# A change to a kernel

A Trainium2 kernel in Tile for eight cores. Each change is traced through the code before it is run; then its result is given, and at the end why.

## The inputs

From the reference program:

~~~python
kernel_name = 'mk_macaron_d1_jaxref_r8_55cd96'
~~~

The reference program's inputs, by name, type and shape, before any split over the cores:

~~~text
L0_attn_x: bfloat16 [8, 512, 128]
L0_attn_w_qkv: bfloat16 [3072, 128]
L0_attn_w_fproj: bfloat16 [64, 32]
L0_attn_b_fproj: bfloat16 [64]
L0_attn_w_out: bfloat16 [128, 1024]
L0_attn_b_out: bfloat16 [128]
L0_ffn_gate_w: bfloat16 [8, 128]
L0_ffn_we_gate: bfloat16 [8, 128, 128]
L0_ffn_we_up: bfloat16 [8, 128, 128]
L0_ffn_we_down: bfloat16 [8, 128, 128]
L0_ffn_ws_gate: bfloat16 [256, 128]
L0_ffn_ws_up: bfloat16 [256, 128]
L0_ffn_ws_down: bfloat16 [128, 256]
~~~

## The kernel

This version passes the check below.

~~~python
import math
from contextlib import ExitStack
import numpy as np
import concourse.bass as bass
import concourse.tile as tile
from concourse import mybir
FP32 = mybir.dt.float32
BF16 = mybir.dt.bfloat16
FP16 = mybir.dt.float16
ACT = mybir.ActivationFunctionType
ALU = mybir.AluOpType
AX = mybir.AxisListType
ENG = mybir.EngineType
T = 4
H = 16
E = 8
CAP = math.ceil(1.25 * 4096 * 2 / 8)
def input_shard_spec():
    eight = ("core_a", "core_b", "hbm")
    return {
        "L0_attn_x": (eight, None, None),
        "L0_attn_w_qkv": (eight, None),
        "L0_attn_w_out": (None, eight),
    }
def _tables():
    n, d = 512, 64
    freqs = np.float32(10000.0) ** (-np.arange(0, d, 2, dtype=np.float32) / np.float32(d))
    pos = np.arange(n, dtype=np.float32)
    ang = (pos[:, None] * freqs).astype(np.float32)
    sin = np.repeat(np.sin(ang), 2, axis=-1)
    cos = np.repeat(np.cos(ang), 2, axis=-1)
    ff = np.arange(1, 17, dtype=np.float32)
    pf = (pos[:, None] * ff).astype(np.float32)
    four = np.concatenate([np.sin(pf), np.cos(pf)], axis=-1)
    perm = np.array([4 * (j % 128) + j // 128 for j in range(n)])
    cosT = np.tile(cos[perm].T, (2, 1))
    sinT = np.tile(sin[perm].T, (2, 1))
    fourT = np.concatenate([four[perm].T, np.ones((1, n))], axis=0)
    return cosT.astype(np.float16), sinT.astype(np.float16), fourT.astype(np.float16)
def kernel(tc, ins, outs):
    nc = tc.nc
    out = outs[0]
    import ml_dtypes
    x = ins["L0_attn_x"]
    groups = [list(range(8))]
    cosT, sinT, fourT = _tables()
    ident_np = np.eye(128)
    cst_np = np.concatenate([ident_np, np.ones((128, 128))], axis=1).astype(ml_dtypes.bfloat16)
    tri_np = np.concatenate([np.triu(np.ones((128, 128)), 1), ident_np, np.ones((128, 128))], axis=1)
    lt_np = np.zeros((64, 128), np.float16)
    for c in range(8):
        lt_np[8 * c : 8 * c + c] = 1.0
    cst_d = nc.inline_tensor(cst_np, "cst")
    tri_d = nc.inline_tensor(tri_np.astype(np.float16), "tri")
    id32_d = nc.inline_tensor(ident_np.astype(np.float32), "id32")
    rope_d = nc.inline_tensor(np.concatenate([cosT, sinT], axis=1), "rope")
    four_d = nc.inline_tensor(fourT, "four")
    lt_d = nc.inline_tensor(lt_np, "ltm")
    pid = nc.sync.partition_id()
    with ExitStack() as st:
        cp = st.enter_context(tc.tile_pool(name="const", bufs=1))
        wp = st.enter_context(tc.tile_pool(name="work", bufs=2))
        ps = st.enter_context(tc.tile_pool(name="ps", bufs=2, space=bass.MemoryType.PSUM))
        st.enter_context(
            tc.manual_schedule(engines={ENG.PE, ENG.Activation, ENG.DVE, ENG.Pool, ENG.SP})
        )
        def bankA(shape, dt=FP32, name="a"):
            return ps.tile(shape, dt, tag="A", name=name)
        def bankB(shape, dt=FP32, name="b"):
            return ps.tile(shape, dt, tag="B", name=name)
        def bankC(shape, dt=FP32, name="c"):
            return ps.tile(shape, dt, tag="C", name=name)
        mm = nc.tensor.matmul
        warm = cp.tile([128, 512], BF16, name="warm")
        nc.gpsimd.memset(warm[:], 0.0)
        xb = cp.tile([128, T, 128], BF16, name="xb")
        nc.sync.dma_start(out=xb[:], in_=x[0, :, :].rearrange("(p t) d -> p t d", t=T))
        gw = cp.tile([8, 128], BF16, name="gw")
        nc.scalar.dma_start(out=gw[:], in_=ins["L0_ffn_gate_w"][:, :])
        nc.scalar.preload_act_table_set("natural_log_exp_and_others")
        cst = cp.tile([128, 256], BF16, name="cst_sb")
        nc.sync.dma_start(out=cst[:], in_=cst_d[:, :])
        ident, ones = cst[:, 0:128], cst[:, 128:256]
        def load_rows(name, n, eng):
            t = cp.tile([128, n, 128], BF16, name="raw_" + name)
            src = ins["L0_ffn_" + name]
            ap = src[:, :] if len(src.shape) == 2 else src[:, :, :].rearrange("e i h -> (e i) h")
            eng.dma_start(out=t[:], in_=ap.rearrange("(p n) h -> p n h", n=n))
            return t
        r_wsg = load_rows("ws_gate", 2, nc.sync)
        r_wsu = load_rows("ws_up", 2, nc.scalar)
        r_weg = load_rows("we_gate", 8, nc.sync)
        id32 = cp.tile([128, 128], FP32, name="id32_sb")
        nc.scalar.dma_start(out=id32[:], in_=id32_d[:, :])
        r_weu = load_rows("we_up", 8, nc.sync)
        r_qkv = cp.tile([128, 3, 128], BF16, name="raw_qkv")
        nc.sync.dma_start(out=r_qkv[:], in_=ins["L0_attn_w_qkv"][:, :].rearrange("(n p) h -> p n h", p=128))
        r_wo = cp.tile([128, 128], BF16, name="raw_wo")
        nc.sync.dma_start(out=r_wo[:], in_=ins["L0_attn_w_out"][:, :])
        r_wed = load_rows("we_down", 8, nc.sync)
        tri = cp.tile([128, 384], FP16, name="tri_sb")
        nc.sync.dma_start(out=tri[:], in_=tri_d[:, :])
        tris, ident16, ones16 = (tri[:, i * 128 : (i + 1) * 128] for i in range(3))
        r_wsd = cp.tile([128, 256], BF16, name="raw_wsd")
        nc.sync.dma_start(out=r_wsd[:], in_=ins["L0_ffn_ws_down"][:, :])
        ltc = cp.tile([8, 128], FP16, name="ltc")
        nc.sync.dma_start(out=ltc[:], in_=lt_d[bass.ds(pid * 8, 8), :])
        rope = cp.tile([128, 1024], FP16, name="rope_sb")
        nc.sync.dma_start(out=rope[:], in_=rope_d[:, :])
        four = cp.tile([33, 512], FP16, name="four_sb")
        nc.sync.dma_start(out=four[:], in_=four_d[:, :])
        wf = cp.tile([128, 33], BF16, name="wf")
        for k in range(2):
            nc.sync.dma_start(out=wf[k * 64 : (k + 1) * 64, 0:32], in_=ins["L0_attn_w_fproj"][:, :])
            nc.sync.dma_start(out=wf[k * 64 : (k + 1) * 64, 32:33], in_=ins["L0_attn_b_fproj"][:].unsqueeze(1))
        bo = cp.tile([1, 128], BF16, name="bo")
        nc.sync.dma_start(out=bo[:], in_=ins["L0_attn_b_out"][:].unsqueeze(0))
        V = cp.tile([128, T, H, 65], BF16, name="V")
        nc.gpsimd.memset(V[:, :, :, 64:65], 1.0)
        eps = cp.tile([128, 1], FP32, name="eps")
        nc.gpsimd.memset(eps[:], 1e-5)
        def pe_warm(n):
            pw = bankB([128, 512], name="pw")
            for _ in range(n):
                mm(pw[:], warm[:, 0:128], warm[:], start=True, stop=True)
        def rsqrt(dst, var):
            n = var.shape[-1]
            ve = wp.tile([128, n], FP32, tag="ve%d" % n, bufs=4, name="ve")
            nc.scalar.activation(ve[:], var, ACT.Ln, bias=eps[:])
            nc.scalar.activation(dst, ve[:], ACT.Exp, scale=-0.5)
        class LnRouter:
            def __init__(self, srcs, name):
                self.srcs = srcs
                mv = self.mv = wp.tile([128, T, 2], FP32, tag="mv", name="mv")
                s6 = wp.tile([128, T, 6], FP32, tag="s6r", name="s6r")
                for t in range(T):
                    nc.vector.bn_stats(s6[:, t, :], srcs[t])
                for t in range(T):
                    nc.vector.bn_aggr(mv[:, t, :], s6[:, t, :])
                self.rstd = wp.tile([128, T], FP32, tag="rstd", name="rstd")
                rsqrt(self.rstd[:], mv[:, :, 1])
                self.xn = [wp.tile([128, 128], FP32, tag="xn%d" % t, name="xn") for t in range(T)]
                self.x16 = cp.tile([128, 512], FP16, name="x16_" + name)
                self.xlo = cp.tile([128, 512], FP16, name="xlo_" + name)
                self.pt = {}
            def bias(self):
                self.nb = wp.tile([128, T], FP32, tag="nb", name="nb")
                nc.vector.scalar_tensor_tensor(self.nb[:], self.mv[:, :, 0], -1.0, self.rstd[:], ALU.mult, ALU.mult)
            def norm(self, t, act=False):
                if act:
                    nc.scalar.activation(
                        self.xn[t][:], self.srcs[t], ACT.Identity, scale=self.rstd[:, t : t + 1], bias=self.nb[:, t : t + 1]
                    )
                else:
                    nc.vector.tensor_scalar(
                        self.xn[t][:], self.srcs[t], self.mv[:, t, 0:1], self.rstd[:, t : t + 1], ALU.subtract, ALU.mult
                    )
            def turn(self, k):
                pt = self.pt[k] = bankC([128, 2, 128], name="ptx")
                for j in range(2):
                    nc.tensor.transpose(pt[:, j, :], self.xn[2 * k + j][:], id32[:])
            def high(self, k, act=False):
                sl = slice(k * 256, (k + 1) * 256)
                flat = self.pt[k][:].rearrange("p t d -> p (t d)")
                (nc.scalar.copy if act else nc.vector.tensor_copy)(self.x16[:, sl], flat)
            def low(self, k):
                sl = slice(k * 256, (k + 1) * 256)
                flat = self.pt[k][:].rearrange("p t d -> p (t d)")
                nc.vector.tensor_tensor(self.xlo[:, sl], flat, self.x16[:, sl], ALU.subtract)
        class W:
            pass
        w = W()
        class Router:
            def __init__(self, x16, xlo, name):
                self.name = name
                pl = self.pl = bankC([128, T, 8], name="pl")
                for t in range(T):
                    sl = slice(t * 128, (t + 1) * 128)
                    mm(pl[:, t, :], x16[:, sl], w.gate[:], start=True, stop=False)
                    mm(pl[:, t, :], xlo[:, sl], w.gate[:], start=False, stop=True)
            def choose(self):
                lg = self.lg = wp.tile([128, T, 8], FP32, tag="lg", name="lg")
                nc.vector.tensor_copy(lg[:], self.pl[:])
                mx = self.mx = wp.tile([128, T, 8], FP32, tag="mx", name="mx")
                for t in range(T):
                    nc.vector.max(mx[:, t, :], lg[:, t, :])
                mask = self.mask = wp.tile([128, T, 8], FP16, tag="mask", name="mask")
                nc.vector.tensor_tensor(mask[:], lg[:], mx[:, :, 1:2].to_broadcast([128, T, 8]), ALU.is_ge)
                pre = self.pre = wp.tile([128, T + 1, 8], FP16, tag="pre", name="pre")
                with nc.allow_low_precision("small integers"):
                    nc.vector.reduce_sum(pre[:, T, :], mask[:].rearrange("p t e -> p e t"), axis=AX.X)
                nc.gpsimd.memset(pre[:, 0, :], 0.0)
            def count(self):
                self.pc = bankC([1, 8], name="pc")
                mm(self.pc[:], ones16[:, 0:1], self.pre[:, T, :], start=True, stop=True)
            def share(self):
                mine = cp.tile([1, 8], FP16, name="mine_" + self.name)
                nc.vector.tensor_copy(mine[:], self.pc[:])
                every = self.every = cp.tile([8, 8], FP16, name="every_" + self.name)
                with tc.collective(replica_groups=groups, shared_outs=[every[:]], sems=1) as cc:
                    (recv,) = cc.sems
                    cc.remote_dma_broadcast_einops(every[:], mine[:], remote_sem=recv, repeat="R p f -> S (R p) f")
                    cc.wait_inc(recv, 16, acquire=[every[:]])
            def prefix(self):
                for t in range(T - 1):
                    nc.gpsimd.tensor_tensor(self.pre[:, t + 1, :], self.pre[:, t, :], self.mask[:, t, :], ALU.add)
            def weights(self):
                s12 = wp.tile([128, T, 1], FP32, tag="s12", name="s12")
                nc.vector.tensor_tensor(s12[:], self.mx[:, :, 0:1], self.mx[:, :, 1:2], ALU.add)
                z = wp.tile([128, T, 8], FP32, tag="z", name="z")
                nc.vector.scalar_tensor_tensor(
                    z[:], self.lg[:], 2.0, s12[:].to_broadcast([128, T, 8]), ALU.mult, ALU.subtract
                )
                th = self.th = wp.tile([128, T, 8], FP32, tag="th", name="th")
                nc.scalar.activation(th[:], z[:], ACT.Tanh, scale=0.5)
            def weights2(self):
                w2 = wp.tile([128, T, 8], FP32, tag="w2", name="w2")
                nc.gpsimd.tensor_scalar(w2[:], self.th[:], 0.5, 0.5, ALU.mult, ALU.add)
                self.comb = wp.tile([128, T, 8], FP32, tag="comb", name="comb")
                nc.gpsimd.tensor_tensor(self.comb[:], w2[:], self.mask[:], ALU.mult)
            def positions(self):
                pp = self.pp = bankC([128, T, 8], name="pp")
                bc = lambda a, n: a.unsqueeze(1).to_broadcast([n, T, 8])
                mm(pp[:], tris, bc(self.pre[:, T, :], 128), start=True, stop=False)
                mm(pp[:], ident16, self.pre[:, 0:T, :], start=False, stop=False)
                mm(pp[:], ltc[:], bc(self.every[:], 8), start=False, stop=True)
                self.ck = wp.tile([128, T, 8], FP32, tag="ck", name="ck")
                nc.vector.scalar_tensor_tensor(self.ck[:], pp[:], float(CAP), self.comb[:], ALU.is_lt, ALU.mult)
        gl = {}
        def glu_mm(j, x16):
            if j < 4 or j % 2 == 0:
                gu = bankA([128, 2, 512], name="gu")
                pg, pu = gu[:, 0, :], gu[:, 1, :]
            else:
                pg, pu = bankB([128, 512], name="pg")[:], bankC([128, 512], name="pu")[:]
            wg = w.sg[:, j, :] if j < 2 else w.eg[:, j - 2, :]
            wu = w.su[:, j, :] if j < 2 else w.eu[:, j - 2, :]
            mm(pg, wg, x16[:], start=True, stop=True)
            mm(pu, wu, x16[:], start=True, stop=True)
            gl[j] = (pg, pu)
        def glu_silu(j, pool=False):
            pg, pu = gl[j]
            sg = wp.tile([128, 512], FP16, tag="sg", bufs=4, name="sg")
            nc.scalar.activation(sg[:], pg, ACT.Silu)
            if pool:
                u = wp.tile([128, 512], FP16, tag="u", name="u")
                nc.scalar.copy(u[:], pu)
                pu = u[:]
            gl[j] = (sg, pu)
        def glu_h(j, hs, pool=False):
            sg, pu = gl[j]
            h = wp.tile([128, 512], FP16, tag="h%d" % j, bufs=1, name="h")
            (nc.gpsimd if pool else nc.vector).tensor_tensor(h[:], pu, sg[:], ALU.mult)
            hs[j] = h
        def glu(j, x16, hs, pool=False):
            glu_mm(j, x16)
            glu_silu(j, pool)
            glu_h(j, hs, pool)
        def down_mm(t, hs):
            sl = slice(t * 128, (t + 1) * 128)
            eo = bankA([128, 8, 128], name="eo")
            for e in range(8):
                mm(eo[:, e, :], hs[2 + e][:, sl], w.ed[:, e, :], start=True, stop=True)
            return eo
        def down_scale(t, eo, ck, act):
            sc = [wp.tile([128, 4, 128], FP16, tag="sc%d" % k, name="sc") for k in range(2)]
            for k in range(2):
                if k == 1 and act:
                    for e in range(4):
                        nc.scalar.mul(sc[1][:, e, :], eo[:, 4 + e, :], ck[:, t, 4 + e : 5 + e])
                else:
                    sl = slice(4 * k, 4 * k + 4)
                    nc.vector.tensor_tensor(
                        sc[k][:], eo[:, sl, :], ck[:, t, sl].unsqueeze(2).to_broadcast([128, 4, 128]), ALU.mult
                    )
            return sc
        def down_shared(t, hs, resid):
            sl = slice(t * 128, (t + 1) * 128)
            py = bankC([128, 128], name="py")
            for j in range(2):
                mm(py[:], hs[j][:, sl], w.sd[:, j, :], start=(j == 0), stop=False)
            if resid is not None:
                mm(py[:], ident, resid, start=False, stop=False)
            return py
        def down_acc(py, sc):
            for e in range(8):
                mm(py[:], ident, sc[e // 4][:, e % 4, :], start=False, stop=(e == 7))
        pe_warm(7)
        pg = bankC([128, 8], BF16, name="pg")
        nc.tensor.transpose(pg[:], gw[:], ident[0:8, 0:8])
        w.gate = cp.tile([128, 8], BF16, name="T_gate")
        w.sg = cp.tile([128, 2, 128], BF16, name="T_sg")
        w.su = cp.tile([128, 2, 128], BF16, name="T_su")
        w.sd = cp.tile([128, 2, 128], BF16, name="T_sd")
        w.eg = cp.tile([128, 8, 128], BF16, name="T_eg")
        w.eu = cp.tile([128, 8, 128], BF16, name="T_eu")
        w.ed = cp.tile([128, 8, 128], BF16, name="T_ed")
        def t_shared():
            pt = bankB([128, 4, 128], BF16, name="pt")
            for j in range(2):
                nc.tensor.transpose(pt[:, j, :], r_wsg[:, j, :], ident)
            for j in range(2):
                nc.tensor.transpose(pt[:, 2 + j, :], r_wsu[:, j, :], ident)
            return pt
        def t_expert(raw, dst):
            pt = bankB([128, 8, 128], BF16, name="pt")
            for j in range(8):
                nc.tensor.transpose(pt[:, j, :], raw[:, j, :], ident)
            dv = dst[:].rearrange("h e (q j) -> h j e q", j=8)
            sv = pt[:].rearrange("h j (e q) -> h j e q", q=16)
            return [(dv[:, :, 4 * k : 4 * k + 4, :], sv[:, :, 4 * k : 4 * k + 4, :]) for k in range(2)]
        def t_down():
            pt = bankB([128, 8, 128], BF16, name="pt")
            for j in range(8):
                nc.tensor.transpose(pt[:, j, :], r_wed[:, j, :], ident)
            dv = w.ed[:].rearrange("m e (q j) -> m j e q", j=8)
            sv = pt[:].rearrange("m j (e q) -> m j e q", q=16)
            nc.scalar.mul(dv, sv, 0.5)
        def t_down_shared():
            pt = bankB([128, 2, 128], BF16, name="pt")
            for j in range(2):
                nc.tensor.transpose(pt[:, j, :], r_wsd[:].rearrange("p (q j) -> p j q", j=2)[:, j, :], ident)
            nc.vector.tensor_scalar(w.sd[:], pt[:], 0.5, None, ALU.mult)
        wmine = cp.tile([128, 6, 128], BF16, name="wmine")
        womine = cp.tile([128, 128], BF16, name="womine")
        wall = cp.tile([128, 8, 6, 128], BF16, name="wall")
        wo = cp.tile([128, 8, 128], BF16, name="wo")
        def t_attn():
            pt = bankB([128, 4, 128], BF16, name="pt")
            for j in range(3):
                nc.tensor.transpose(pt[:, j, :], r_qkv[:, j, :], ident)
            nc.tensor.transpose(pt[:, 3, :], r_wo[:], ident)
            nc.vector.tensor_copy(wmine[:, 0:3, :], pt[:, 0:3, :])
            nc.vector.tensor_copy(womine[:], pt[:, 3, :])
            rv = wmine[:, 3:6, :].rearrange("p c (h i) -> p c h i", h=2)
            sv = wmine[:, 0:3, :].rearrange("p c (h i two) -> p c h i two", h=2, two=2)
            nc.gpsimd.tensor_scalar(rv[:, :, :, 0:32], sv[:, :, :, :, 1], -1.0, 0.0, ALU.mult, ALU.add)
            nc.gpsimd.tensor_copy(rv[:, :, :, 32:64], sv[:, :, :, :, 0])
        def share_attn():
            with tc.collective(replica_groups=groups, shared_outs=[wall[:]], sems=1) as cc:
                (recv,) = cc.sems
                cc.remote_dma_broadcast_einops(
                    wall[:].rearrange("p r c d -> p r (c d)"), wmine[:].rearrange("p c d -> p (c d)"),
                    remote_sem=recv, repeat="R p f -> S p R f",
                )
                cc.wait_inc(recv, 16, acquire=[wall[:]])
        def share_wo():
            with tc.collective(replica_groups=groups, shared_outs=[wo[:]], sems=1) as cc:
                (recv,) = cc.sems
                cc.remote_dma_broadcast_einops(wo[:], womine[:], remote_sem=recv, repeat="R p f -> S p R f")
                cc.wait_inc(recv, 16, acquire=[wo[:]])
        def block(g):
            return wall[:, g // 3, g % 3, :]
        def rblock(g):
            return wall[:, g // 3, 3 + g % 3, :]
        pts = t_shared()
        l0 = LnRouter([xb[:, t, :] for t in range(T)], "f1")
        nc.scalar.copy(w.gate[:], pg[:])
        nc.scalar.preload_act_table(ACT.Silu)
        l0.norm(0)
        l0.norm(1)
        nc.vector.tensor_copy(w.sg[:], pts[:, 0:2, :])
        nc.vector.tensor_copy(w.su[:], pts[:, 2:4, :])
        l0.norm(2)
        l0.norm(3)
        l0.turn(0)
        l0.turn(1)
        l0.high(0)
        l0.high(1, True)
        l0.low(0)
        l0.low(1)
        x16, xlo = l0.x16, l0.xlo
        eg = t_expert(r_weg, w.eg)
        nc.scalar.copy(*eg[0])
        hs = {}
        glu_mm(0, x16)
        eu = t_expert(r_weu, w.eu)
        nc.vector.tensor_copy(*eu[0])
        r1 = Router(x16, xlo, "f1")
        glu_mm(1, x16)
        glu_silu(0)
        r1.choose()
        r1.count()
        glu_silu(1)
        nc.scalar.copy(*eg[1])
        glu_h(0, hs)
        r1.share()
        glu_mm(2, x16)
        glu_silu(2)
        glu_h(1, hs)
        nc.vector.tensor_copy(*eu[1])
        glu_mm(3, x16)
        glu_silu(3)
        glu_h(2, hs)
        t_attn()
        share_attn()
        glu_mm(4, x16)
        glu_silu(4, True)
        glu_h(3, hs)
        r1.weights()
        glu_h(4, hs, True)
        glu_mm(5, x16)
        glu_silu(5)
        glu_h(5, hs)
        t_down()
        r1.prefix()
        r1.weights2()
        glu_mm(6, x16)
        glu_silu(6)
        glu_h(6, hs)
        t_down_shared()
        share_wo()
        glu_mm(7, x16)
        glu_silu(7, True)
        glu_h(7, hs, True)
        r1.positions()
        glu_mm(8, x16)
        glu_silu(8)
        glu_h(8, hs)
        pf = bankB([33, 128], BF16, name="pf")
        nc.tensor.transpose(pf[:], wf[:], ident)
        wfT = cp.tile([33, 128], BF16, name="wfT")
        nc.scalar.copy(wfT[:], pf[:])
        glu_mm(9, x16)
        glu_silu(9)
        glu_h(9, hs)
        nc.scalar.preload_act_table_set("natural_log_exp_and_others")
        fenc = cp.tile([128, 512], FP16, name="fenc")
        x1 = cp.tile([128, T, 128], FP32, name="x1")
        xa = cp.tile([128, T, 128], FP16, name="xa")
        xaT = cp.tile([128, 512], FP16, name="xaT")
        mv1 = cp.tile([128, T, 2], FP32, name="mv1")
        rstd1 = cp.tile([128, T], FP32, name="rstd1")
        def ln1_a(t, py):
            nc.scalar.copy(x1[:, t, :], py[:])
            s6 = wp.tile([128, 6], FP32, tag="s6", bufs=4, name="s6")
            nc.vector.bn_stats(s6[:], x1[:, t, :])
            nc.vector.bn_aggr(mv1[:, t, :], s6[:])
        def ln1_b(t, n):
            rsqrt(rstd1[:, t : t + n], mv1[:, t : t + n, 1])
            for k in range(t, t + n):
                nc.vector.tensor_scalar(
                    xa[:, k, :], x1[:, k, :], mv1[:, k, 0:1], rstd1[:, k : k + 1], ALU.subtract, ALU.mult
                )
        def ln1_c(t):
            pt = bankB([128, 128], FP16, name="ptn")
            nc.tensor.transpose(pt[:], xa[:, t, :], ident16)
            nc.scalar.copy(xaT[:, t * 128 : (t + 1) * 128], pt[:])
        pvs = {}
        def proj_v(t):
            pv = pvs[t] = bankA([128, 2, 512], name="pv")
            for k in range(2):
                for b in range(4):
                    mm(pv[:, k, b * 128 : (b + 1) * 128], xaT[:, t * 128 : (t + 1) * 128], block(16 + 4 * k + b), start=True, stop=True)
        def copy_v(t):
            nc.scalar.copy(V[:, t, :, 0:64], pvs[t][:].rearrange("p k (h d) -> p (k h) d", d=64))
        ck = r1.ck
        eo0 = down_mm(0, hs)
        eo1 = down_mm(1, hs)
        sc0 = down_scale(0, eo0, ck, False)
        py0 = down_shared(0, hs, xb[:, 0, :])
        down_acc(py0, sc0)
        sc1 = down_scale(1, eo1, ck, True)
        eo2 = down_mm(2, hs)
        py1 = down_shared(1, hs, xb[:, 1, :])
        down_acc(py1, sc1)
        sc2 = down_scale(2, eo2, ck, False)
        ln1_a(0, py0)
        eo3 = down_mm(3, hs)
        py2 = down_shared(2, hs, xb[:, 2, :])
        down_acc(py2, sc2)
        ln1_a(1, py1)
        sc3 = down_scale(3, eo3, ck, True)
        ln1_b(0, 2)
        ln1_a(2, py2)
        ln1_c(0)
        ln1_c(1)
        ln1_b(2, 1)
        py3 = down_shared(3, hs, xb[:, 3, :])
        down_acc(py3, sc3)
        ln1_a(3, py3)
        ln1_b(3, 1)
        proj_v(0)
        pfe = bankC([128, 512], name="pfe")
        mm(pfe[:], wfT[:], four[:], start=True, stop=True)
        ln1_c(2)
        ln1_c(3)
        nc.vector.tensor_copy(fenc[:], pfe[:])
        attnT = cp.tile([128, 8, 512], FP16, name="attnT")
        recs = cp.tile([128, H, T], FP32, name="recs")
        rot = {}
        def proj_mm(c, which):
            g = c + (8 if which == 0 else 0)
            p1 = bankB([128, 512], name="p1")
            mm(p1[:], block(g), xaT[:], start=True, stop=True)
            p2 = bankB([128, 512], name="p2")
            mm(p2[:], rblock(g), xaT[:], start=True, stop=True)
            return p1, p2
        def rope_mul(p, k):
            t = wp.tile([128, 512], FP16, tag="t%d" % k, bufs=3, name="t")
            nc.vector.tensor_tensor(t[:], p[k][:], rope[:, 512 * k : 512 * k + 512], ALU.mult)
            return t
        def proj(c, which):
            p = proj_mm(c, which)
            return rope_mul(p, 0), rope_mul(p, 1)
        def rope_f(tt, eng):
            t1f = wp.tile([128, 512], FP16, tag="t1f", bufs=3, name="t1f")
            eng.tensor_tensor(t1f[:], tt[0][:], fenc[:], ALU.add)
            return t1f, tt[1]
        def rope_add(c, which, tt, eng):
            r = wp.tile([128, 512], FP16, tag="r%d" % which, bufs=3, name="r")
            eng.tensor_tensor(r[:], tt[0][:], tt[1][:], ALU.add)
            rot[c, which] = r
        Ps = {}
        def scores(c, kt):
            S = bankA([128, 2, 512], name="S")
            kr, qr = rot[c, 0], rot[c, 1]
            for h2 in range(2):
                rows = slice(h2 * 64, (h2 + 1) * 64)
                mm(S[:, h2, :], kr[rows, kt * 128 : (kt + 1) * 128], qr[rows, :], start=True, stop=True)
            if kt == 0:
                Ps[c] = wp.tile([128, T, 2, 512], BF16, tag="P", name="P")
            return S
        def expo(c, kt, S):
            nc.scalar.activation(Ps[c][:, kt, :, :], S[:], ACT.Exp, scale=0.125)
        aos = {}
        pos = {}
        def pv(c, h2, kts=range(T)):
            hh = 2 * c + h2
            if 0 in kts:
                pos[c, h2] = bankC([128, T, 65], name="po")
            po = pos[c, h2]
            for kt in kts:
                for qt in range(T):
                    mm(
                        po[:, qt, :], Ps[c][:, kt, h2, qt * 128 : (qt + 1) * 128], V[:, kt, hh, :],
                        start=(kt == 0 and qt == 0), stop=(kt == T - 1), skip_group_check=True,
                    )
        def recip(c, h2):
            nc.vector.reciprocal(recs[:, 2 * c + h2, :], pos[c, h2][:, :, 64])
        def norm(c, h2):
            if h2 == 0:
                aos[c] = wp.tile([128, T, 128], FP16, tag="ao", name="ao")
            nc.vector.tensor_tensor(
                aos[c][:, :, h2 * 64 : (h2 + 1) * 64], pos[c, h2][:, :, 0:64],
                recs[:, 2 * c + h2, :].unsqueeze(2).to_broadcast([128, T, 64]), ALU.mult,
            )
        backs = {}
        def back_T(c):
            pt = (bankC if c < 6 else bankA)([128, T, 128], FP16, name="pt")
            for t in range(T):
                nc.tensor.transpose(pt[:, t, :], aos[c][:, t, :], ident16)
            backs[c] = pt
        def back_copy(c):
            nc.vector.tensor_copy(attnT[:, c, :], backs[c][:].rearrange("p t d -> p (t d)"))
        pyo = []
        def oproj(k, stop=False):
            for t in range(T):
                mm(
                    pyo[t // 2][:, t % 2, :], attnT[:, k, t * 128 : (t + 1) * 128], wo[:, k, :],
                    start=False, stop=stop, skip_group_check=True,
                )
        tk = proj(0, 0)
        copy_v(0)
        tk = rope_f(tk, nc.gpsimd)
        proj_v(1)
        copy_v(1)
        tq = proj(0, 1)
        rope_add(0, 0, tk, nc.vector)
        tq = rope_f(tq, nc.vector)
        rope_add(0, 1, tq, nc.vector)
        proj_v(2)
        copy_v(2)
        tk = proj(1, 0)
        proj_v(3)
        copy_v(3)
        S = scores(0, 0)
        tk = rope_f(tk, nc.gpsimd)
        rope_add(1, 0, tk, nc.gpsimd)
        for c in range(8):
            expo(c, 0, S)
            S = scores(c, 1)
            expo(c, 1, S)
            if c == 0:
                tq = proj(1, 1)
                tq = rope_f(tq, nc.gpsimd)
            else:
                if c > 1:
                    back_T(c - 2)
                pv(c - 1, 0)
                recip(c - 1, 0)
                if c > 1:
                    back_copy(c - 2)
                norm(c - 1, 0)
            if c == 7:
                pyo.extend(bankB([128, 2, 128], name="pyo") for _ in range(2))
                for t in range(T):
                    mm(pyo[t // 2][:, t % 2, :], id32[:], x1[:, t, :], start=(t % 2 == 0), stop=False, skip_group_check=True)
                    mm(pyo[t // 2][:, t % 2, :], ones[0:1, :], bo[:], start=False, stop=False, skip_group_check=True)
            S = scores(c, 2)
            expo(c, 2, S)
            if c < 6:
                p = proj_mm(c + 2, 0)
                t1 = rope_mul(p, 0)
                if c < 7:
                    rope_add(c + 1, 1, tq, nc.vector)
                tk = (t1, rope_mul(p, 1))
                tk = rope_f(tk, nc.gpsimd)
                rope_add(c + 2, 0, tk, nc.gpsimd)
            elif c < 7:
                rope_add(c + 1, 1, tq, nc.vector)
            S = scores(c, 3)
            expo(c, 3, S)
            if c > 0:
                pv(c - 1, 1)
                recip(c - 1, 1)
            if c < 7:
                S = scores(c + 1, 0)
            if c < 6:
                p = proj_mm(c + 2, 1)
                t1 = rope_mul(p, 0)
                if c > 0:
                    norm(c - 1, 1)
                tq = (t1, rope_mul(p, 1))
                tq = rope_f(tq, nc.gpsimd)
            elif c > 0:
                norm(c - 1, 1)
            if c == 7:
                back_T(6)
                back_copy(6)
                pv(7, 0, (0, 1, 2))
                pv(7, 1, (0, 1, 2))
                for k in range(7):
                    oproj(k)
        pv(7, 0, (3,))
        recip(7, 0)
        pv(7, 1, (3,))
        recip(7, 1)
        norm(7, 0)
        norm(7, 1)
        back_T(7)
        nc.scalar.copy(attnT[:, 7, :], backs[7][:].rearrange("p t d -> p (t d)"))
        oproj(7, True)
        x2 = cp.tile([128, T, 128], FP32, name="x2")
        l2 = LnRouter([pyo[t // 2][:, t % 2, :] for t in range(T)], "f2")
        l2.bias()
        l2.norm(0)
        l2.norm(1)
        l2.norm(2, True)
        l2.norm(3, True)
        nc.scalar.preload_act_table(ACT.Silu)
        l2.turn(0)
        l2.turn(1)
        for k in range(2):
            l2.high(k)
        for k in range(2):
            l2.low(k)
        x16, xlo = l2.x16, l2.xlo
        hs = {}
        glu_mm(0, x16)
        glu_silu(0)
        r2 = Router(x16, xlo, "f2")
        glu_mm(1, x16)
        glu_silu(1)
        r2.choose()
        r2.count()
        glu_h(0, hs)
        r2.share()
        glu_h(1, hs)
        glu(2, x16, hs)
        r2.prefix()
        r2.weights()
        glu(3, x16, hs, True)
        r2.weights2()
        for k in range(2):
            nc.scalar.copy(x2[:, 2 * k : 2 * k + 2, :], pyo[k][:])
        glu(4, x16, hs)
        glu(5, x16, hs)
        glu(6, x16, hs, True)
        r2.positions()
        glu(7, x16, hs)
        glu(8, x16, hs)
        glu(9, x16, hs)
        ck = r2.ck
        res = [cp.tile([128, 2, 128], BF16, name="res%d" % k) for k in range(2)]
        gath = [cp.tile([128, 8, 256], BF16, name="gath%d" % k) for k in range(2)]
        def final(t, py):
            nc.vector.tensor_tensor(res[t // 2][:, t % 2, :], py[:], x2[:, t, :], ALU.add)
        def gather(k):
            with tc.collective(replica_groups=groups, shared_outs=[gath[k][:]], sems=1) as cc:
                (recv,) = cc.sems
                cc.remote_dma_broadcast_einops(
                    gath[k][:], res[k][:].rearrange("p t d -> p (t d)"), remote_sem=recv, repeat="R p f -> S p R f"
                )
                cc.wait_inc(recv, 16, acquire=[gath[k][:]])
            nc.sync.dma_start(
                out=out[:, :, :].rearrange("r (p t) d -> p r t d", t=T)[:, :, 2 * k : 2 * k + 2, :],
                in_=gath[k][:].rearrange("p r (t d) -> p r t d", t=2),
            )
        eo0 = down_mm(0, hs)
        eo1 = down_mm(1, hs)
        sc0 = down_scale(0, eo0, ck, False)
        py0 = down_shared(0, hs, None)
        down_acc(py0, sc0)
        sc1 = down_scale(1, eo1, ck, True)
        eo2 = down_mm(2, hs)
        py1 = down_shared(1, hs, None)
        down_acc(py1, sc1)
        final(0, py0)
        sc2 = down_scale(2, eo2, ck, False)
        final(1, py1)
        gather(0)
        eo3 = down_mm(3, hs)
        py2 = down_shared(2, hs, None)
        down_acc(py2, sc2)
        sc3 = down_scale(3, eo3, ck, True)
        final(2, py2)
        py3 = down_shared(3, hs, None)
        down_acc(py3, sc3)
        final(3, py3)
        gather(1)
~~~

## The check

Each version is built for the chip and then run in the instruction-level simulator with its race detector on. The run must end, and the outputs must be finite and agree with the reference within bounds. A version can fail by a data race, a semaphore race, a deadlock, NaN or inf, wrong values, a read of memory that it has not written, or a refusal by the build. The simulator fills memory that was never written with NaN and refuses most reads of bytes that still belong to an earlier tile. Tile gives a tile its slot at its first write; tiles of one tag take their slots in the order in which the code first writes them, while other ready work may be reordered; a deadlock over slots is found when the kernel is built.

## Change 1, to the kernel above

~~~diff
--- before.py
+++ after.py
@@ -113,8 +113,8 @@
         for k in range(2):
             nc.sync.dma_start(out=wf[k * 64 : (k + 1) * 64, 0:32], in_=ins["L0_attn_w_fproj"][:, :])
             nc.sync.dma_start(out=wf[k * 64 : (k + 1) * 64, 32:33], in_=ins["L0_attn_b_fproj"][:].unsqueeze(1))
-        bo = cp.tile([1, 128], BF16, name="bo")
-        nc.sync.dma_start(out=bo[:], in_=ins["L0_attn_b_out"][:].unsqueeze(0))
+        bo = cp.tile([128, 128], BF16, name="bo")
+        nc.sync.dma_start(out=bo[:], in_=ins["L0_attn_b_out"][:].unsqueeze(0).to_broadcast([128, 128]))
         V = cp.tile([128, T, H, 65], BF16, name="V")
         nc.gpsimd.memset(V[:, :, :, 64:65], 1.0)
         eps = cp.tile([128, 1], FP32, name="eps")
@@ -179,11 +179,16 @@
                     mm(pl[:, t, :], x16[:, sl], w.gate[:], start=True, stop=False)
                     mm(pl[:, t, :], xlo[:, sl], w.gate[:], start=False, stop=True)
             def choose(self):
+                self.choose_a()
+                self.choose_b()
+            def choose_a(self):
                 lg = self.lg = wp.tile([128, T, 8], FP32, tag="lg", name="lg")
                 nc.vector.tensor_copy(lg[:], self.pl[:])
-                mx = self.mx = wp.tile([128, T, 8], FP32, tag="mx", name="mx")
+                self.mx = mx = wp.tile([128, T, 8], FP32, tag="mx", name="mx")
                 for t in range(T):
                     nc.vector.max(mx[:, t, :], lg[:, t, :])
+            def choose_b(self):
+                lg, mx = self.lg, self.mx
                 mask = self.mask = wp.tile([128, T, 8], FP16, tag="mask", name="mask")
                 nc.vector.tensor_tensor(mask[:], lg[:], mx[:, :, 1:2].to_broadcast([128, T, 8]), ALU.is_ge)
                 pre = self.pre = wp.tile([128, T + 1, 8], FP16, tag="pre", name="pre")
@@ -228,7 +233,7 @@
                 nc.vector.scalar_tensor_tensor(self.ck[:], pp[:], float(CAP), self.comb[:], ALU.is_lt, ALU.mult)
         gl = {}
         def glu_mm(j, x16):
-            if j < 4 or j % 2 == 0:
+            if j < 3 or j % 2 == 0:
                 gu = bankA([128, 2, 512], name="gu")
                 pg, pu = gu[:, 0, :], gu[:, 1, :]
             else:
@@ -258,25 +263,25 @@
             glu_h(j, hs, pool)
         def down_mm(t, hs):
             sl = slice(t * 128, (t + 1) * 128)
-            eo = bankA([128, 8, 128], name="eo")
+            eo = [bankB([128, 4, 128], name="eo"), bankC([128, 4, 128], name="eo")]
             for e in range(8):
-                mm(eo[:, e, :], hs[2 + e][:, sl], w.ed[:, e, :], start=True, stop=True)
+                mm(eo[e // 4][:, e % 4, :], hs[2 + e][:, sl], w.ed[:, e, :], start=True, stop=True)
             return eo
         def down_scale(t, eo, ck, act):
             sc = [wp.tile([128, 4, 128], FP16, tag="sc%d" % k, name="sc") for k in range(2)]
             for k in range(2):
                 if k == 1 and act:
                     for e in range(4):
-                        nc.scalar.mul(sc[1][:, e, :], eo[:, 4 + e, :], ck[:, t, 4 + e : 5 + e])
+                        nc.scalar.mul(sc[1][:, e, :], eo[1][:, e, :], ck[:, t, 4 + e : 5 + e])
                 else:
                     sl = slice(4 * k, 4 * k + 4)
                     nc.vector.tensor_tensor(
-                        sc[k][:], eo[:, sl, :], ck[:, t, sl].unsqueeze(2).to_broadcast([128, 4, 128]), ALU.mult
+                        sc[k][:], eo[k][:], ck[:, t, sl].unsqueeze(2).to_broadcast([128, 4, 128]), ALU.mult
                     )
             return sc
         def down_shared(t, hs, resid):
             sl = slice(t * 128, (t + 1) * 128)
-            py = bankC([128, 128], name="py")
+            py = bankA([128, 128], name="py")
             for j in range(2):
                 mm(py[:], hs[j][:, sl], w.sd[:, j, :], start=(j == 0), stop=False)
             if resid is not None:
@@ -374,33 +379,34 @@
         nc.scalar.copy(*eg[0])
         hs = {}
         glu_mm(0, x16)
+        glu_silu(0)
         eu = t_expert(r_weu, w.eu)
-        nc.vector.tensor_copy(*eu[0])
+        nc.scalar.copy(*eu[0])
+        glu_mm(1, x16)
+        glu_h(0, hs)
         r1 = Router(x16, xlo, "f1")
-        glu_mm(1, x16)
-        glu_silu(0)
-        r1.choose()
-        r1.count()
         glu_silu(1)
         nc.scalar.copy(*eg[1])
-        glu_h(0, hs)
-        r1.share()
         glu_mm(2, x16)
+        r1.choose_a()
         glu_silu(2)
         glu_h(1, hs)
+        r1.choose_b()
         nc.vector.tensor_copy(*eu[1])
         glu_mm(3, x16)
+        r1.count()
         glu_silu(3)
         glu_h(2, hs)
+        r1.share()
         t_attn()
         share_attn()
         glu_mm(4, x16)
         glu_silu(4, True)
         glu_h(3, hs)
-        r1.weights()
         glu_h(4, hs, True)
         glu_mm(5, x16)
         glu_silu(5)
+        r1.weights()
         glu_h(5, hs)
         t_down()
         r1.prefix()
@@ -409,10 +415,9 @@
         glu_silu(6)
         glu_h(6, hs)
         t_down_shared()
-        share_wo()
         glu_mm(7, x16)
-        glu_silu(7, True)
-        glu_h(7, hs, True)
+        glu_silu(7)
+        glu_h(7, hs)
         r1.positions()
         glu_mm(8, x16)
         glu_silu(8)
@@ -426,6 +431,10 @@
         glu_h(9, hs)
         nc.scalar.preload_act_table_set("natural_log_exp_and_others")
         fenc = cp.tile([128, 512], FP16, name="fenc")
+        pfe = bankA([128, 512], name="pfe")
+        mm(pfe[:], wfT[:], four[:], start=True, stop=True)
+        nc.scalar.copy(fenc[:], pfe[:])
+        share_wo()
         x1 = cp.tile([128, T, 128], FP32, name="x1")
         xa = cp.tile([128, T, 128], FP16, name="xa")
         xaT = cp.tile([128, 512], FP16, name="xaT")
@@ -481,11 +490,8 @@
         ln1_a(3, py3)
         ln1_b(3, 1)
         proj_v(0)
-        pfe = bankC([128, 512], name="pfe")
-        mm(pfe[:], wfT[:], four[:], start=True, stop=True)
         ln1_c(2)
         ln1_c(3)
-        nc.vector.tensor_copy(fenc[:], pfe[:])
         attnT = cp.tile([128, 8, 512], FP16, name="attnT")
         recs = cp.tile([128, H, T], FP32, name="recs")
         rot = {}
@@ -554,6 +560,11 @@
         def back_copy(c):
             nc.vector.tensor_copy(attnT[:, c, :], backs[c][:].rearrange("p t d -> p (t d)"))
         pyo = []
+        x1b = cp.tile([128, T, 128], FP32, name="x1b")
+        def out_init(k):
+            pyo.append(bankB([128, 2, 128], name="pyo"))
+            for t in range(2):
+                mm(pyo[k][:, t, :], id32[:], x1b[:, 2 * k + t, :], start=(t == 0), stop=False, skip_group_check=True)
         def oproj(k, stop=False):
             for t in range(T):
                 mm(
@@ -577,6 +588,7 @@
         S = scores(0, 0)
         tk = rope_f(tk, nc.gpsimd)
         rope_add(1, 0, tk, nc.gpsimd)
+        nc.gpsimd.tensor_tensor(x1b[:], x1[:], bo[:].unsqueeze(1).to_broadcast([128, T, 128]), ALU.add)
         for c in range(8):
             expo(c, 0, S)
             S = scores(c, 1)
@@ -593,10 +605,7 @@
                     back_copy(c - 2)
                 norm(c - 1, 0)
             if c == 7:
-                pyo.extend(bankB([128, 2, 128], name="pyo") for _ in range(2))
-                for t in range(T):
-                    mm(pyo[t // 2][:, t % 2, :], id32[:], x1[:, t, :], start=(t % 2 == 0), stop=False, skip_group_check=True)
-                    mm(pyo[t // 2][:, t % 2, :], ones[0:1, :], bo[:], start=False, stop=False, skip_group_check=True)
+                oproj(1)
             S = scores(c, 2)
             expo(c, 2, S)
             if c < 6:
@@ -609,38 +618,55 @@
                 rope_add(c + 2, 0, tk, nc.gpsimd)
             elif c < 7:
                 rope_add(c + 1, 1, tq, nc.vector)
+                out_init(0)
+            else:
+                oproj(2)
+                oproj(3)
             S = scores(c, 3)
             expo(c, 3, S)
             if c > 0:
                 pv(c - 1, 1)
                 recip(c - 1, 1)
+                norm(c - 1, 1)
             if c < 7:
                 S = scores(c + 1, 0)
             if c < 6:
                 p = proj_mm(c + 2, 1)
                 t1 = rope_mul(p, 0)
-                if c > 0:
-                    norm(c - 1, 1)
                 tq = (t1, rope_mul(p, 1))
                 tq = rope_f(tq, nc.gpsimd)
-            elif c > 0:
-                norm(c - 1, 1)
+            elif c < 7:
+                out_init(1)
+                oproj(0)
             if c == 7:
+                oproj(4)
                 back_T(6)
                 back_copy(6)
                 pv(7, 0, (0, 1, 2))
                 pv(7, 1, (0, 1, 2))
-                for k in range(7):
-                    oproj(k)
+                oproj(5)
+                oproj(6)
         pv(7, 0, (3,))
         recip(7, 0)
         pv(7, 1, (3,))
         recip(7, 1)
-        norm(7, 0)
-        norm(7, 1)
-        back_T(7)
-        nc.scalar.copy(attnT[:, 7, :], backs[7][:].rearrange("p t d -> p (t d)"))
-        oproj(7, True)
+        aos[7] = wp.tile([128, T, 128], FP16, tag="ao", name="ao")
+        for k in range(2):
+            sl = slice(2 * k, 2 * k + 2)
+            for h2 in range(2):
+                nc.vector.tensor_tensor(
+                    aos[7][:, sl, h2 * 64 : (h2 + 1) * 64], pos[7, h2][:, sl, 0:64],
+                    recs[:, 14 + h2, sl].unsqueeze(2).to_broadcast([128, 2, 64]), ALU.mult,
+                )
+            pt = bankA([128, 2, 128], FP16, name="pt")
+            for j in range(2):
+                nc.tensor.transpose(pt[:, j, :], aos[7][:, 2 * k + j, :], ident16)
+            nc.scalar.copy(attnT[:, 7, k * 256 : (k + 1) * 256], pt[:].rearrange("p t d -> p (t d)"))
+            for t in range(2 * k, 2 * k + 2):
+                mm(
+                    pyo[k][:, t % 2, :], attnT[:, 7, t * 128 : (t + 1) * 128], wo[:, 7, :],
+                    start=False, stop=True, skip_group_check=True,
+                )
         x2 = cp.tile([128, T, 128], FP32, name="x2")
         l2 = LnRouter([pyo[t // 2][:, t % 2, :] for t in range(T)], "f2")
         l2.bias()
@@ -667,13 +693,13 @@
         glu_h(0, hs)
         r2.share()
         glu_h(1, hs)
+        for k in range(2):
+            nc.scalar.copy(x2[:, 2 * k : 2 * k + 2, :], pyo[k][:])
         glu(2, x16, hs)
         r2.prefix()
         r2.weights()
         glu(3, x16, hs, True)
         r2.weights2()
-        for k in range(2):
-            nc.scalar.copy(x2[:, 2 * k : 2 * k + 2, :], pyo[k][:])
         glu(4, x16, hs)
         glu(5, x16, hs)
         glu(6, x16, hs, True)
~~~

### Trace

1. The hunks, in order:
- `bo` grows from [1,128] to [128,128] BF16 and is loaded by a broadcast DMA.
- `choose` splits into `choose_a` (lg, mx) and `choose_b` (mask, pre).
- `glu_mm` sends j=3 to tags B and C.
- `down_mm` makes two one-bank tiles, B and C; `down_scale` indexes `eo[k]`; `py` moves to tag A.
- The first FFN is reordered: silu(0) is earlier, `eu[0]` is copied by ScalarE, count/share/weights come later, and j=7 uses VectorE.
- `pfe` moves to tag A before the down phase and ScalarE writes `fenc`; `share_wo` comes after it.
- `x1b` is new (2 KiB per partition), `out_init(k)` is new, and the `oproj` calls are spread over c=6 and c=7.
- `norm(c-1,1)` moves up.
- The c=7 tail is split into two halves with `pt` in tag A.
- The `x2` copies move before `glu(2)`.

2. PSUM space. Tag A's largest tile is [128,2,512] FP32, 4 KiB, so two slots take 4 banks. Tags B and C have a 2 KiB maximum, so two slots each take 4 banks. The new `eo` tiles are 4*128*4 = 2048 bytes, exactly one bank. The total stays at 8 banks. Each `mm` output in `down_mm` is 128 columns inside one bank.

3. `bo`. The DRAM source [1,128] gets step 0 over 128 partitions; the Trainium skill allows a DMA source to repeat, and only the destination must name each element once. Its one reader is the Pool add: x1 [128,4,128] FP32 plus `bo[:].unsqueeze(1)` broadcast to [128,4,128]. Both operands are in SBUF, which Pool can read. Mixed dtypes also occur in `comb` (FP32 by FP16). `x1[:, 3, :]` is written in `ln1_a(3, py3)`, before the add. The x1+bo sum equals the removed two-matmul seed.

4. First FFN, tag B in order: pw s0, pts s1, eg s0, eu s1, pg3 s0, attn pt s1, pg5 s0, down pt s1, shared-down pt s0, pg7 s1, pf s0, pg9 s1. Could pg3 wait for something behind itself? It needs `nc.scalar.copy(*eg[1])`, which stands before `glu_mm(2)`. attn pt needs `*eu[1]`, written before `glu_mm(3)`. pg5 needs silu(3), and pg7 needs the ScalarE `mul` of `t_down`. Every releasing reader precedes its waiter.

5. Tag C: pg s0, ptx0 s1, ptx1 s0, pl s1, pu3 s0, pc s1, pu5 s0, pu7 s1, pp s0, pu9 s1. pu3 needs high(1)/low(1). pc needs the `lg` copy in `choose_a`. pu5 needs `glu_h(3)`, pu7 needs the `mine` copy in `share`, pp needs `glu_h(5)`, and pu9 needs `glu_h(7)`, now on VectorE. Tag A: gu0 s0, gu1 s1, gu2 s0 after `glu_h(0)`, gu4 s1 after `glu_h(1)`, gu6, gu8, pfe s0 after `glu_h(6)`. No cycle forms.

6. Weights against readers. `glu_mm(2)` and `glu_mm(3)` read experts 0 and 1, from `eg[0]` and `eu[0]`, which cover e=0..3. `glu_mm(5)` reads expert 3. `glu_mm(6)` is the first to read expert 4, after both second halves. `count` reads `pre[:, T]` from `choose_b`, called earlier. `weights` uses lg and mx, and `weights2` follows it. `positions` still follows prefix, comb and share. The names `self.lg` and `self.mx` are set in `choose_a`.

7. `pfe` reads `wfT`, copied by ScalarE before `glu_mm(9)`, and `four`. `fenc` is complete before `rope_f`. `share_wo` reads `womine` from `t_attn`; its acquire covers `wo`, whose first reader is now `oproj(0)` at c=6, far later. The move changes no operand.

8. Down phase. B: eo0 s0 (after the wfT copy), eo1 s1 (after silu(9)), eo2 s0 (after sc0[0]), eo3 s1 (after sc1[0]), ptn0 s0, ptn1 s1. ptn1 needs `sc3[0]`, and `down_scale(3)` stands before `ln1_c`. C: eo0 s0 after ck has read pp, eo1 s1 after `glu_h(9)`, and so on. A: py0 s1 after gu8, py1 s0 after the fenc copy, py2 s1 after `ln1_a(0)`, py3 s0 after `ln1_a(1)`, pv0 s1 after `ln1_a(2)`. All are readable in order. The sc tiles with two slots reuse sc0 only after `down_acc(py0)`.

9. Attention loop. At c=0 `norm` is skipped because of `if c > 0`. At c=3 `norm(2,1)` simply precedes the rope multiplies; it needs `pv(2,1)` and recip, issued just before. At c=6 `out_init(0)` takes a B slot after the c=5 projection's rope multiply; `out_init(1)` takes the other. Does any B tile follow while both are held? `proj_mm` is guarded by `c < 6`, and back_T(6) uses bankA, so none does in attention.

10. Accumulation. Does start at t=0 wipe t=1? In each bank the t=0 matmul clears the bits and writes its columns; t=1 with start=False finds clear bits and overwrites, as the skill's PSUM page describes for the first matmul only. Later `oproj` calls add to set bits. The terms are k=0 at c=6, and 1, 2, 3, 4, 5, 6 at c=7, then 7 in the tail: each once. attnT[4] comes from back_copy at c=6, 5 at c=7, and 6 just before `oproj(5)`.

11. Tail. `aos[7]` needs aos[5]'s slot, freed by `back_T(5)` at c=7. Half k=0 writes both h2 column halves for t=0,1, transposes them into [128,2,128] FP16, and copies 256 columns of attnT; `recs[:, 14 + h2, sl]` was filled by the two recips. k=1 does t=2,3 into `pyo[1]`. A slots: back pt follows expo(7,2), tail pt0 follows expo(7,3), and tail pt1 follows `back_copy(6)`. VectorE's LN reads of pyo[0] are in another bank than the PE writes to pyo[1], and Tile's bank-level deps order the same-bank pairs within each tile.

12. Second FFN. The riskiest slot is pg3's, now in B: both B slots hold pyo. It needs the LN reads of pyo[0] and its `x2` copy. On ScalarE the copies come behind silu(0) and silu(1), whose matmuls precede `glu_mm(3)` on PE. The copies depend on nothing from `glu_mm(3)` on, so it closes: they free pyo[0] before `glu(2)`. Without that move j=3 in B would have been a concern; the two hunks match.

13. Second down phase: py2 in A needs `final(0, py0)` and py3 needs `final(1, py1)`, both earlier. `gather` is unchanged. SBUF grows by about 2 KiB; the large tiles (P 16 KiB, wall 12, V and attnT 8 each, gath 8) leave wide room.

14. Weighing: no step found a missing writer, a lost wait or a slot cycle. The riskiest new access is the first write of pg3 into a bank held by pyo, closed by `nc.scalar.copy(x2[:, 2 * k : 2 * k + 2, :], pyo[k][:])` standing before `glu(2, x16, hs)`. The forecast is a pass, with residual doubt over the slot order as built and the broadcast DMA.

Verdict before the run: it passes the check (chance of passing: 86 in 100).

### Result

The version passed the check.

## Why change 1 passed

A near version deadlocked:

~~~text
concourse.bass_interp.DeadlockException: Deadlock detected!
Tile pg_1433 (needed by I-1435, InstMatmult from kernel.py::243) is waiting for a slot of tag 'B' of pool 'ps' (bufs=2); all of that tag's slots are held by pyo_1157, pyo_1187.
If the tiles on a line above must be live at the same time, raise bufs= for their tag or give some of them another tag.
Core 0, ins I-1436, InstMatmult from kernel.py::244 deadlocked waiting for instruction I-1435, InstMatmult from kernel.py::243 to start in instruction I-1436
Core 0, ins I-1438, InstActivation from kernel.py::249 deadlocked waiting for instruction I-1435, InstMatmult from kernel.py::243 to complete in instruction I-1438
[cut]
~~~

From that version to this one:

~~~diff
--- before.py
+++ after.py
@@ -694,4 +694,6 @@
         r2.share()
         glu_h(1, hs)
+        for k in range(2):
+            nc.scalar.copy(x2[:, 2 * k : 2 * k + 2, :], pyo[k][:])
         glu(2, x16, hs)
         r2.prefix()
@@ -699,6 +701,4 @@
         glu(3, x16, hs, True)
         r2.weights2()
-        for k in range(2):
-            nc.scalar.copy(x2[:, 2 * k : 2 * k + 2, :], pyo[k][:])
         glu(4, x16, hs)
         glu(5, x16, hs)
~~~

The easiest place to break is tag `B` in the second FFN. `out_init` puts `pyo` in both of its two slots, and the last readers are the two `nc.scalar.copy(x2[...], pyo[k][:])`. This change also sends j=3 to `B` through `if j < 3 or j % 2 == 0`.

In the near version the copies stood after `glu(3, x16, hs, True)`. The `pg` matmul waited for a `pyo` slot. The Silu waited for that matmul. The copies that free `pyo` stood behind the Silu in ScalarE's order. The message gives the first two links: `pg_1433` waits while `pyo_1157` and `pyo_1187` hold the tag, and an InstActivation waits for I-1435. That j is 3 is likely; the code supplies the last link.

Placed before `glu(2, x16, hs)`, the copies need only `pyo` and earlier ScalarE work, so both slots can come free. The original kept j=3 in tag `A`, and its first GLU tile in `B` was j=5, after the copies.

The rule is that a tile gets its slot at first write and, if all of that tag's slots are held, waits until a holder's last access is done. `pc` of `r2.count()` is earlier but is in `C`, so the message names `pg`.

On a chip. No chip run of this version is shown, and a pass in the simulator leaves that open.

The trace in hindsight. Step 12 decided it: it tied j=3 in `B` to the moved copies ("Without that move j=3 in B would have been a concern"), and the near run turns that concern into a deadlock. The same step ranked pg3's slot as "The riskiest slot", and the message names `pg`. The pass settles, in the simulator, step 14's doubts over slot order and the broadcast load of `bo`. Steps 4, 5 and 8 rested on slots assigned in code order, which the pass agrees with but does not display.

To carry over. When a change moves a tile into a PSUM tag whose slots are all held by long-lived tiles, check that the holders' last readers stand ahead of the new tile's own consumers on the same engine.
